# Building the bf16 identity and the attention mask on chip from fp32 inputs, with matching changes to the start-up semaphore counts

A Trainium2 kernel in raw Bass, reviewed for correctness before it was run.

## The reference

~~~python
import numpy as np
import jax
import jax.numpy as jnp
def _softmax(x, axis=-1):
    return jax.nn.softmax(x, axis=axis)
def _gelu(x):
    return jax.nn.gelu(x, approximate=True)
def _silu(x):
    return jax.nn.silu(x)
def _sigmoid(x):
    return jax.nn.sigmoid(x)
def _layernorm(x, axis=-1, eps=1e-05):
    m = jnp.mean(x, axis=axis, keepdims=True)
    v = jnp.var(x, axis=axis, keepdims=True)
    return (x - m) / jnp.sqrt(v + eps)
def _scatter_add(tgt, idx, src, axis=0):
    return tgt.at[idx].add(src)
def _segment_sum(src, seg, n):
    return jax.ops.segment_sum(src, seg, n)
kernel_name = 'mk_recurrent_d1_jaxref_r8_aba9d5'
def setup_inputs(seed: int=0):
    np.random.seed(seed)
    _w = jnp.asarray
    def _L0_attn_setup():
        import jax, jax.numpy as jnp
        import numpy as np
        DIM = 128
        HEADS = 16
        DIM_HEAD = DIM // HEADS
        LATENT = DIM // 4
        SCALE = DIM_HEAD ** (-0.5)
        key = jax.random.key(seed)
        ks = jax.random.split(key, 8)
        B, S = (2, 256)
        init = lambda k, shape, fan_in: jax.random.normal(k, shape, jnp.float32) * fan_in ** (-0.5)
        return {'x': jax.random.normal(ks[0], (B, S, DIM), jnp.float32), 'Wq': init(ks[1], (DIM, DIM), DIM), 'bq': jnp.zeros((DIM,), jnp.float32), 'Wl': init(ks[2], (DIM, LATENT), DIM), 'bl': jnp.zeros((LATENT,), jnp.float32), 'Wk': init(ks[3], (LATENT, DIM), LATENT), 'bk': jnp.zeros((DIM,), jnp.float32), 'Wv': init(ks[4], (LATENT, DIM), LATENT), 'bv': jnp.zeros((DIM,), jnp.float32), 'Wo': init(ks[5], (DIM, DIM), DIM), 'bo': jnp.zeros((DIM,), jnp.float32)}
    _L0_attn_in = _L0_attn_setup()
    def _L0_ffn_setup():
        import jax, jax.numpy as jnp
        import numpy as np
        DIM = 128
        DEPTH = 6
        HEADS = 16
        DIM_HEAD = 64
        WINDOW = 32
        INNER = HEADS * DIM_HEAD
        DIM_INNER = int(DIM * 4 * 2 / 3)
        QK_SCALE = 8.0
        def shift_tokens(t):
            a, s = jnp.split(t, 2, -1)
            s = jnp.pad(s, ((0, 0), (1, 0), (0, 0)))[:, :-1]
            return jnp.concatenate([a, s], -1)
        def l2norm(t):
            return t / jnp.maximum(jnp.linalg.norm(t, axis=-1, keepdims=True), 1e-12)
        def rotate_half(x):
            x1, x2 = jnp.split(x, 2, -1)
            return jnp.concatenate([-x2, x1], -1)
        def rotary_tables(n):
            half = jnp.arange(0, DIM_HEAD, 2, dtype=jnp.float32)
            inv_freq = 1.0 / 10000.0 ** (half / DIM_HEAD)
            t = jnp.arange(n, dtype=jnp.float32)
            freqs = t[:, None] * inv_freq[None, :]
            freqs = jnp.concatenate([freqs, freqs], -1)
            base_scale = (half + 0.4 * DIM_HEAD) / (1.4 * DIM_HEAD)
            power = (t - n // 2) / (WINDOW // 2)
            scale = base_scale[None, :] ** power[:, None]
            scale = jnp.concatenate([scale, scale], -1)
            return (freqs, scale)
        def local_attention(q, k, v):
            b, h, n, d = q.shape
            w = WINDOW
            nw = n // w
            bq = q.reshape(b, h, nw, w, d)
            bk = k.reshape(b, h, nw, w, d)
            bv = v.reshape(b, h, nw, w, d)
            def look(t):
                p = jnp.pad(t, ((0, 0), (0, 0), (1, 0), (0, 0), (0, 0)))
                return jnp.concatenate([p[:, :, :nw], p[:, :, 1:]], axis=3)
            bk2, bv2 = (look(bk), look(bv))
            seq = jnp.arange(n).reshape(nw, w)
            seq_p = jnp.pad(seq, ((1, 0), (0, 0)), constant_values=-1)
            jt = jnp.concatenate([seq_p[:nw], seq_p[1:]], axis=1)
            it = seq[:, :, None]
            jb = jt[:, None, :]
            mask = (it < jb) | (it > jb + w) | (jb == -1)
            sim = jnp.einsum('bhwie,bhwje->bhwij', bq, bk2) * QK_SCALE
            sim = jnp.where(mask, -jnp.finfo(sim.dtype).max, sim)
            attn = jax.nn.softmax(sim, -1)
            out = jnp.einsum('bhwij,bhwje->bhwie', attn, bv2)
            return out.reshape(b, h, n, d)
        def attn_layer(x, Wqkv, qs, ksc, Wo):
            b, n, _ = x.shape
            qkv = x @ Wqkv
            q, k, v = jnp.split(qkv, 3, -1)
            sh = lambda t: t.reshape(b, n, HEADS, DIM_HEAD).transpose(0, 2, 1, 3)
            q, k, v = (sh(q), sh(k), sh(v))
            q = l2norm(q) * qs
            k = l2norm(k) * ksc
            freqs, scale = rotary_tables(n)
            cos, sin = (jnp.cos(freqs), jnp.sin(freqs))
            q = q * cos * scale + rotate_half(q) * sin * scale
            inv = 1.0 / scale
            k = k * cos * inv + rotate_half(k) * sin * inv
            out = local_attention(q, k, v)
            out = out.transpose(0, 2, 1, 3).reshape(b, n, INNER)
            return out @ Wo
        def ffn_layer(x, g, bln, W1, b1, W2, b2):
            mu = x.mean(-1, keepdims=True)
            var = ((x - mu) ** 2).mean(-1, keepdims=True)
            xn = (x - mu) / jnp.sqrt(var + 1e-05) * g + bln
            hg = xn @ W1 + b1
            a, gate = jnp.split(hg, 2, -1)
            return a * jax.nn.gelu(gate, approximate=False) @ W2 + b2
        key = jax.random.key(seed)
        ks = jax.random.split(key, 8)
        B, N = (2, 256)
        init = lambda k, shape: jax.random.normal(k, shape, jnp.float32) * 0.02
        return {'x': jax.random.normal(ks[0], (B, N, DIM), jnp.float32), 'Wqkv': init(ks[1], (DEPTH, DIM, 3 * INNER)), 'q_scale': jnp.ones((DEPTH, DIM_HEAD), jnp.float32), 'k_scale': jnp.ones((DEPTH, DIM_HEAD), jnp.float32), 'Wo': init(ks[2], (DEPTH, INNER, DIM)), 'ln_g': jnp.ones((DEPTH, DIM), jnp.float32), 'ln_b': jnp.zeros((DEPTH, DIM), jnp.float32), 'W1': init(ks[3], (DEPTH, DIM, 2 * DIM_INNER)), 'b1': jnp.zeros((DEPTH, 2 * DIM_INNER), jnp.float32), 'W2': init(ks[4], (DEPTH, DIM_INNER, DIM)), 'b2': jnp.zeros((DEPTH, DIM), jnp.float32)}
    _L0_ffn_in = _L0_ffn_setup()
    _d = {'L0_attn_x': _L0_attn_in['x'], 'L0_attn_Wq': _L0_attn_in['Wq'], 'L0_attn_bq': _L0_attn_in['bq'], 'L0_attn_Wl': _L0_attn_in['Wl'], 'L0_attn_bl': _L0_attn_in['bl'], 'L0_attn_Wk': _L0_attn_in['Wk'], 'L0_attn_bk': _L0_attn_in['bk'], 'L0_attn_Wv': _L0_attn_in['Wv'], 'L0_attn_bv': _L0_attn_in['bv'], 'L0_attn_Wo': _L0_attn_in['Wo'], 'L0_attn_bo': _L0_attn_in['bo'], 'L0_ffn_Wqkv': _L0_ffn_in['Wqkv'], 'L0_ffn_q_scale': _L0_ffn_in['q_scale'], 'L0_ffn_k_scale': _L0_ffn_in['k_scale'], 'L0_ffn_Wo': _L0_ffn_in['Wo'], 'L0_ffn_ln_g': _L0_ffn_in['ln_g'], 'L0_ffn_ln_b': _L0_ffn_in['ln_b'], 'L0_ffn_W1': _L0_ffn_in['W1'], 'L0_ffn_b1': _L0_ffn_in['b1'], 'L0_ffn_W2': _L0_ffn_in['W2'], 'L0_ffn_b2': _L0_ffn_in['b2']}
    _x0 = _d['L0_attn_x']
    _d['L0_attn_x'] = jax.random.normal(jax.random.fold_in(jax.random.key(seed), 1), (4, 512, 128), dtype=_x0.dtype)
    del _x0
    return _d
def reference(L0_attn_x, L0_attn_Wq, L0_attn_bq, L0_attn_Wl, L0_attn_bl, L0_attn_Wk, L0_attn_bk, L0_attn_Wv, L0_attn_bv, L0_attn_Wo, L0_attn_bo, L0_ffn_Wqkv, L0_ffn_q_scale, L0_ffn_k_scale, L0_ffn_Wo, L0_ffn_ln_g, L0_ffn_ln_b, L0_ffn_W1, L0_ffn_b1, L0_ffn_W2, L0_ffn_b2):
    def _L0_attn_ref(x, Wq, bq, Wl, bl, Wk, bk, Wv, bv, Wo, bo):
        import jax, jax.numpy as jnp
        import numpy as np
        DIM = 128
        HEADS = 16
        DIM_HEAD = DIM // HEADS
        LATENT = DIM // 4
        SCALE = DIM_HEAD ** (-0.5)
        B, S, D = x.shape
        H, Dh = (HEADS, DIM_HEAD)
        q = (x @ Wq + bq).reshape(B, S, H, Dh)
        latent = x @ Wl + bl
        k = (latent @ Wk + bk).reshape(B, S, H, Dh)
        v = (latent @ Wv + bv).reshape(B, S, H, Dh)
        scores = jnp.einsum('bihd,bjhd->bhij', q, k) * SCALE
        attn = jax.nn.softmax(scores, axis=-1)
        out = jnp.einsum('bhij,bjhd->bihd', attn, v).reshape(B, S, D)
        out = out @ Wo + bo
        return out
    def _L0_ffn_ref(x, Wqkv, q_scale, k_scale, Wo, ln_g, ln_b, W1, b1, W2, b2):
        import jax, jax.numpy as jnp
        import numpy as np
        DIM = 128
        DEPTH = 6
        HEADS = 16
        DIM_HEAD = 64
        WINDOW = 32
        INNER = HEADS * DIM_HEAD
        DIM_INNER = int(DIM * 4 * 2 / 3)
        QK_SCALE = 8.0
        def shift_tokens(t):
            a, s = jnp.split(t, 2, -1)
            s = jnp.pad(s, ((0, 0), (1, 0), (0, 0)))[:, :-1]
            return jnp.concatenate([a, s], -1)
        def l2norm(t):
            return t / jnp.maximum(jnp.linalg.norm(t, axis=-1, keepdims=True), 1e-12)
        def rotate_half(x):
            x1, x2 = jnp.split(x, 2, -1)
            return jnp.concatenate([-x2, x1], -1)
        def rotary_tables(n):
            half = jnp.arange(0, DIM_HEAD, 2, dtype=jnp.float32)
            inv_freq = 1.0 / 10000.0 ** (half / DIM_HEAD)
            t = jnp.arange(n, dtype=jnp.float32)
            freqs = t[:, None] * inv_freq[None, :]
            freqs = jnp.concatenate([freqs, freqs], -1)
            base_scale = (half + 0.4 * DIM_HEAD) / (1.4 * DIM_HEAD)
            power = (t - n // 2) / (WINDOW // 2)
            scale = base_scale[None, :] ** power[:, None]
            scale = jnp.concatenate([scale, scale], -1)
            return (freqs, scale)
        def local_attention(q, k, v):
            b, h, n, d = q.shape
            w = WINDOW
            nw = n // w
            bq = q.reshape(b, h, nw, w, d)
            bk = k.reshape(b, h, nw, w, d)
            bv = v.reshape(b, h, nw, w, d)
            def look(t):
                p = jnp.pad(t, ((0, 0), (0, 0), (1, 0), (0, 0), (0, 0)))
                return jnp.concatenate([p[:, :, :nw], p[:, :, 1:]], axis=3)
            bk2, bv2 = (look(bk), look(bv))
            seq = jnp.arange(n).reshape(nw, w)
            seq_p = jnp.pad(seq, ((1, 0), (0, 0)), constant_values=-1)
            jt = jnp.concatenate([seq_p[:nw], seq_p[1:]], axis=1)
            it = seq[:, :, None]
            jb = jt[:, None, :]
            mask = (it < jb) | (it > jb + w) | (jb == -1)
            sim = jnp.einsum('bhwie,bhwje->bhwij', bq, bk2) * QK_SCALE
            sim = jnp.where(mask, -jnp.finfo(sim.dtype).max, sim)
            attn = jax.nn.softmax(sim, -1)
            out = jnp.einsum('bhwij,bhwje->bhwie', attn, bv2)
            return out.reshape(b, h, n, d)
        def attn_layer(x, Wqkv, qs, ksc, Wo):
            b, n, _ = x.shape
            qkv = x @ Wqkv
            q, k, v = jnp.split(qkv, 3, -1)
            sh = lambda t: t.reshape(b, n, HEADS, DIM_HEAD).transpose(0, 2, 1, 3)
            q, k, v = (sh(q), sh(k), sh(v))
            q = l2norm(q) * qs
            k = l2norm(k) * ksc
            freqs, scale = rotary_tables(n)
            cos, sin = (jnp.cos(freqs), jnp.sin(freqs))
            q = q * cos * scale + rotate_half(q) * sin * scale
            inv = 1.0 / scale
            k = k * cos * inv + rotate_half(k) * sin * inv
            out = local_attention(q, k, v)
            out = out.transpose(0, 2, 1, 3).reshape(b, n, INNER)
            return out @ Wo
        def ffn_layer(x, g, bln, W1, b1, W2, b2):
            mu = x.mean(-1, keepdims=True)
            var = ((x - mu) ** 2).mean(-1, keepdims=True)
            xn = (x - mu) / jnp.sqrt(var + 1e-05) * g + bln
            hg = xn @ W1 + b1
            a, gate = jnp.split(hg, 2, -1)
            return a * jax.nn.gelu(gate, approximate=False) @ W2 + b2
        for i in range(DEPTH):
            x = attn_layer(shift_tokens(x), Wqkv[i], q_scale[i], k_scale[i], Wo[i]) + x
            x = ffn_layer(shift_tokens(x), ln_g[i], ln_b[i], W1[i], b1[i], W2[i], b2[i]) + x
        return x
    x = L0_attn_x
    xn = _layernorm(x, axis=-1)
    s = _L0_attn_ref(xn, L0_attn_Wq, L0_attn_bq, L0_attn_Wl, L0_attn_bl, L0_attn_Wk, L0_attn_bk, L0_attn_Wv, L0_attn_bv, L0_attn_Wo, L0_attn_bo)
    g = _silu(_L0_ffn_ref(xn, L0_ffn_Wqkv, L0_ffn_q_scale, L0_ffn_k_scale, L0_ffn_Wo, L0_ffn_ln_g, L0_ffn_ln_b, L0_ffn_W1, L0_ffn_b1, L0_ffn_W2, L0_ffn_b2))
    x = x + s * g
    return x
_drawn_inputs = setup_inputs
def setup_inputs(seed=0):
    import zlib
    import numpy as np
    out = dict(_drawn_inputs(seed))
    spreads = {'L0_attn_bq': (0.0, 0.8),
     'L0_attn_bl': (0.0, 0.1),
     'L0_attn_bk': (0.0, 2.0),
     'L0_attn_bv': (0.0, 0.1),
     'L0_attn_bo': (0.0, 0.1),
     'L0_ffn_q_scale': (1.0, 0.6),
     'L0_ffn_k_scale': (1.0, 0.6),
     'L0_ffn_ln_g': (1.0, 0.6),
     'L0_ffn_ln_b': (0.0, 0.8),
     'L0_ffn_b1': (0.0, 0.8),
     'L0_ffn_b2': (0.0, 0.398)}
    factors = {'L0_ffn_Wqkv': 3.111, 'L0_ffn_Wo': 3.14, 'L0_ffn_W1': 8.0, 'L0_ffn_W2': 8.0}
    for name, (base, spread) in spreads.items():
        noise = np.random.default_rng([zlib.crc32(name.encode()), seed]).standard_normal(out[name].shape)
        drawn = base * np.exp(spread * noise) if base else spread * noise
        out[name] = jnp.asarray(drawn.astype(out[name].dtype))
    for name, factor in factors.items():
        out[name] = (out[name] * factor).astype(out[name].dtype)
    return out
~~~

## The kernel before

This version passed the check below.

Parts that the change does not touch are left out, as marked.

~~~python
import concourse.bass as bass
from concourse import mybir
from contextlib import ExitStack
import numpy as np
B, S, D = 4, 512, 128
T = B * S
NT = T // 128
H = 16
DH = D // H
LAT = D // 4
DEPTH = 6
HD = 64
INNER = H * HD
PAIRS = INNER // 128
W = 32
NW = S // W
HID = int(D * 4 * 2 / 3)
HT = HID // 128
TAIL = HID - HT * 128
HN = HT + 1
NU = B * HN
NPAR = 5 + 2 * HN
NEG = -1e30
def gated_stack_kernel(nc, x, wq0, wl0, wk0, wv0, vec0, wog0, qkv, wo, par, w1, w2,
                       rot, mask, const, constb, out):
    f32, bf16 = mybir.dt.float32, mybir.dt.bfloat16
    ALU, ACT, AX = mybir.AluOpType, mybir.ActivationFunctionType, mybir.AxisListType
    ds = bass.ds
    ctx = ExitStack()
    with ctx:
        def sb(name, shape, dt=f32):
            return ctx.enter_context(nc.sbuf_tensor(name, shape, dt))
        def sem(name):
            return ctx.enter_context(nc.semaphore(name))
        x_tok = sb("x_tok", [128, NT, D])
        xT = sb("xT", [128, T])
        sT = sb("sT", [128, T])
        xs = sb("xs", [128, B, S])
        rot_sb = sb("rot_sb", [128, 4, S])
        mask_sb = sb("mask_sb", [128, 1024], bf16)
        const_sb = sb("const_sb", [128, 608])
        identb = sb("identb", [128, 128], bf16)
        ident = const_sb[:, 0:128]
        centre = const_sb[:, 128:256]
        pickrow = const_sb[:, 256:384]
        pickden = const_sb[:, 384:512]
        headsum = const_sb[:, 512:576].rearrange("p (a m) -> p a m", a=2)
        mean128 = const_sb[:, 576:608]
        slab = sb("slab", [128, 3, 128])
        wo_sb = sb("wo_sb", [128, 128])
        par_all = sb("par_all", [128, DEPTH * NPAR])
        par_sb = sb("par_sb", [128, NPAR])
        w1_sb = sb("w1_sb", [128, 2 * HID])
        w2_sb = sb("w2_sb", [128, HN, 128])
        big = sb("big", [128, 15 * T])
        def region(n, k=1):
            return big[:, n * T:(n + k) * T]
        qE, kE, uq, uk, xsw, qr, kr, sqq, sqk, M, P, oT = (region(n) for n in range(12))
        V = [region(12).rearrange("p (w c) -> p w c", c=128), region(13).rearrange("p (w c) -> p w c", c=128)]
        xsw = xsw.rearrange("p (w c) -> p w c", c=128)
        Mv = M.rearrange("p (h w c) -> p h w c", h=2, c=64)
        Pv = P.rearrange("p (h w c) -> p h w c", h=2, c=64)
        rq_row = sb("rq_row", [128, 2, NW + 1, W])
        mx_row = sb("mx_row", [128, 2, NW + 1, W])
        dn_row = sb("dn_row", [128, 2, NW + 1, W])
        ss_t = sb("ss_t", [128, NW, 32])
        rn = sb("rn", [128, 4, NW])
        SKEW = NW + 2
        red = sb("red", [128, 2, 2 * SKEW])
        rsum = sb("rsum", [128, 2, 2 * SKEW])
        rk8 = sb("rk8", [128, 2, NW])
        mx = sb("mx", [128, 2, NW])
        dn = sb("dn", [128, 2, NW])
        rd = sb("rd", [128, 2, NW])
        half = sb("half", [128, 64])
        xc, xsq, xn = region(0), region(1), region(2)
        gel = region(4).rearrange("p (s t) -> p s t", s=4)
        hid = region(7, 2)[:, 0:2 * HN * 512].rearrange("p (a j t) -> p a j t", a=2, j=HN)
        var_sb, rstd_sb = region(10)[:, 0:512], region(10)[:, 512:1024]
        x_n = region(10).rearrange("p (n d) -> p n d", d=D)
        gate, fin = region(0), region(1)
        qst = region(0, 2).bitcast(bf16).rearrange("p (h t) -> p h t", h=H)
        kst = region(2, 2).bitcast(bf16).rearrange("p (h t) -> p h t", h=H)
        PT = region(4, 8).rearrange("p (a c k t) -> p a c k t", a=2, c=4, k=4)
        V32 = region(12).rearrange("p (k h c) -> p k h c", k=4, c=32)
        l0 = region(13, 2)
        qf, kf, raw, rden = (l0[:, 512 * n:512 * n + 512] for n in range(4))
        onorm = region(14).rearrange("p (g t) -> p g t", g=4)
        pieces = sb("pieces", [128, 2, 3, 512], bf16)
        latA = sb("latA", [64, 512])
        mx0 = sb("mx0", [128, H, 4])
        mneg = sb("mneg", [128, 4, H])
        mpc = sb("mpc", [128, 4, 3, H], bf16)
        mrows = sb("mrows", [48, 512], bf16)
        st6 = sb("st6", [128, NT, 6])
        mv = sb("mv", [128, NT, 2])
        rstd0 = sb("rstd0", [128, NT])
        wl0_sb = sb("wl0_sb", [128, LAT])
        wk0_sb = sb("wk0_sb", [LAT, 128])
        wv0_sb = sb("wv0_sb", [LAT + 1, 128])
        vec0_sb = sb("vec0_sb", [128, 4])
        wog_sb = sb("wog_sb", [128, 4, 128])
        wq0_sb = sb("wq0_sb", [128, 128])
        scratch = nc.dram_tensor("piece_scratch", [2, 3, 128, 512], bf16, kind="Internal").ap()
        X = ctx.enter_context(nc.psum_tensor("X", [128, 2048], f32))
        Y = ctx.enter_context(nc.psum_tensor("Y", [128, 2048], f32))
        def pairs(t, h):
            a = t[:, h]
            return bass.AP(a.tensor, a.offset, [list(a.ap[0]), [W, NW], [1, 2 * W]])
        def bank(t, n, k=1):
            return t[:, 512 * n:512 * (n + k)]
        ld_x, ld_c, ld_w0 = [sem(f"ld_x{q}") for q in range(4)], sem("ld_c"), sem("ld_w0")
        init_v, init_p = sem("init_v"), sem("init_p")
        i_var, i_rstd, i_xn, i_tr, i_xT = (sem(n) for n in ("i_var", "i_rstd", "i_xn", "i_tr", "i_xT"))
        dv = sem("dv")
        a_q, a_lat, a_latA, a_kv, a_pc, a_v = (sem(n) for n in ("a_q", "a_lat", "a_latA", "a_kv", "a_pc", "a_v"))
        a_scr, a_st, a_s, a_mx, a_mp, a_mt, a_mr, a_mrow = (
            sem(n) for n in ("a_scr", "a_st", "a_s", "a_mx", "a_mp", "a_mt", "a_mr", "a_mrow"))
        a_sT, a_exp, a_pv, a_raw, a_den, a_rec, a_on, a_acc, a_out = (
            sem(n) for n in ("a_sT", "a_exp", "a_pv", "a_raw", "a_den", "a_rec", "a_on", "a_acc", "a_out"))
        ld_qkv, ld_wo = sem("ld_qkv"), sem("ld_wo")
        xs_ok, xsw_ok, par_ok = sem("xs_ok"), sem("xsw_ok"), sem("par_ok")
        p_mm, p_ev = sem("p_mm"), sem("p_ev")
        v_mm, v_ev = sem("v_mm"), sem("v_ev")
        ss_mm, ss_tr, rn_ok, rq_ok, m_ok = (sem(n) for n in ("ss_mm", "ss_tr", "rn_ok", "rq_ok", "m_ok"))
        u_ok, c_ok, sh_ok, r_ok = (sem(n) for n in ("u_ok", "c_ok", "sh_ok", "r_ok"))
        s_mm, s_rd, s_sub, e_ok, d_ok, pn_ok = (sem(n) for n in ("s_mm", "s_rd", "s_sub", "e_ok", "d_ok", "pn_ok"))
        o_mm, o_ev, y_mm, y_add = (sem(n) for n in ("o_mm", "o_ev", "y_mm", "y_add"))
        ld_w = sem("ld_w")
        c_mm, c_ev, var_mm, var_ev, rs_ok, rb_mm, t_ok, xn_ok = (
            sem(n) for n in ("c_mm", "c_ev", "var_mm", "var_ev", "rs_ok", "rb_mm", "t_ok", "xn_ok"))
        h_mm, g_ok, h_ok, z_mm, z_add = (sem(n) for n in ("h_mm", "g_ok", "h_ok", "z_mm", "z_add"))
        f_g, f_p, f_tr, f_o, st = (sem(n) for n in ("f_g", "f_p", "f_tr", "f_o", "st"))
        sm, lo, po = sem("sm"), sem("lo"), sem("po")
        passed = sem("passed")
        block = ctx.enter_context(nc.Block())
        def stand(eng):
            eng.sem_inc(passed, 1)
        @block.sync
        def _(sp):
            xv = x.rearrange("(n p) d -> p n d", p=128)
            for q in range(4):
                sp.dma_start(x_tok[:, 4 * q:4 * q + 4, :], xv[:, 4 * q:4 * q + 4, :]).then_inc(ld_x[q], 16)
            sp.dma_start(const_sb[:], const).then_inc(ld_c, 16)
            sp.dma_start(identb[:], constb).then_inc(ld_c, 16)
            for dst, src in ((wq0_sb, wq0), (wl0_sb, wl0), (wk0_sb, wk0), (wv0_sb, wv0), (vec0_sb, vec0)):
                sp.dma_start(dst[:], src).then_inc(ld_w0, 16)
            sp.dma_start(wog_sb[:], wog0.rearrange("p (g m) -> p g m", g=4)).then_inc(ld_w0, 16)
            sp.dma_start(rot_sb[:], rot.rearrange("p (a t) -> p a t", a=4)).then_inc(ld_c, 16)
            sp.dma_start(mask_sb[:], mask).then_inc(ld_c, 16)
            sp.dma_start(par_all[:], par).then_inc(ld_c, 16)
            sp.dma_start(slab[:], qkv[0]).then_inc(ld_qkv, 16)
            sp.dma_start(wo_sb[:], wo[0]).then_inc(ld_wo, 16)
            sp.dma_start(w1_sb[:], w1[0]).then_inc(ld_w, 16)
            sp.dma_start(w2_sb[:, 0:HT, :], w2[0, 0:HT * 128].rearrange("(j p) n -> p j n", p=128)).then_inc(ld_w, 16)
            sp.dma_start(w2_sb[0:TAIL, HT, :], w2[0, HT * 128:HID]).then_inc(ld_w, 16)
            sp.wait_ge(init_p, 6)
            with sp.Fori(0, B) as b:
                for t in range(2):
                    sp.wait_ge(a_pc, 2 * b + 1 + t)
                    sp.dma_start(scratch[t].rearrange("c p t -> p c t"), pieces[:, t]).then_inc(a_scr, 16)
                sp.wait_ge(a_scr, 32 * b + 32)
                stand(sp)
                sp.wait_ge(a_sT, 32 * b + 1)
                for c in range(3):
                    for p in range(3):
                        sp.dma_start(qst[24 * p + 8 * c:24 * p + 8 * c + 8, :, :],
                                     scratch[0, p].rearrange("(r h) t -> r h t", h=H)).then_inc(a_st, 16)
                for c in range(3):
                    sp.dma_start(kst[24 * c:24 * c + 24, :, :],
                                 scratch[1].rearrange("c (r h) t -> (c r) h t", h=H)).then_inc(a_st, 16)
                sp.wait_ge(a_mr, b + 1)
                for p in range(3):
                    sp.dma_start(qst[96 + p:97 + p, :, :], mrows[16 * p:16 * p + 16, :]).then_inc(a_mrow, 16)
            def next_pair(it):
                sp.wait_ge(v_mm, 4 * it + 4)
                stand(sp)
                sp.dma_start(slab[:], qkv[it + 1]).then_inc(ld_qkv, 16)
                sp.wait_ge(y_mm, 4 * it + 4)
                stand(sp)
                sp.dma_start(wo_sb[:], wo[it + 1]).then_inc(ld_wo, 16)
            with sp.Fori(0, DEPTH - 1) as L:
                with sp.Fori(0, PAIRS) as hp:
                    next_pair(L * PAIRS + hp)
                sp.wait_ge(z_mm, 4 * L + 4)
                stand(sp)
                sp.dma_start(w1_sb[:], w1[L + 1]).then_inc(ld_w, 16)
                sp.dma_start(w2_sb[:, 0:HT, :],
                             w2[L + 1, 0:HT * 128].rearrange("(j p) n -> p j n", p=128)).then_inc(ld_w, 16)
                sp.dma_start(w2_sb[0:TAIL, HT, :], w2[L + 1, HT * 128:HID]).then_inc(ld_w, 16)
            with sp.Fori(0, PAIRS - 1) as hp:
                next_pair((DEPTH - 1) * PAIRS + hp)
            ov = out.rearrange("(n p) d -> p n d", p=128)
            for q in range(4):
                sp.wait_ge(f_o, q + 1)
                sp.dma_start(ov[:, 4 * q:4 * q + 4, :], x_tok[:, 4 * q:4 * q + 4, :]).then_inc(st, 16)
            sp.wait_ge(st, 64)
        @block.tensor
        def _(pe):
            def mm(o, l, r, start=True, stop=True, **k):
                return pe.matmul(o, l, r, start=start, stop=stop, **k)
            pe.wait_ge(ld_c, 80)
            for n in range(NT):
                pe.wait_ge(i_xn, n + 1)
                pe.transpose(Y[:, n * 128:n * 128 + 128], x_n[:, n, :], ident).then_inc(i_tr, 1)
            pe.wait_ge(ld_w0, 96)
            pe.wait_ge(i_xT, 4)
            pe.sem_inc(a_sT, 1)
            pe.sem_inc(s_mm, 2)
            pe.sem_inc(o_mm, 1)
            with pe.Fori(0, B) as b:
                xb = xT[:, ds(b * S, S)]
                pe.wait_ge(a_out, b + 1)
                mm(bank(Y, 0), wq0_sb[:], xb).then_inc(a_q, 1)
                mm(bank(Y, 1)[0:LAT], wl0_sb[:], xb).then_inc(a_lat, 1)
                pe.wait_ge(a_latA, b + 1)
                mm(bank(Y, 2), wk0_sb[:], latA[0:LAT, :])
                for k in range(4):
                    i = mm(bank(Y, 3)[:, 128 * k:128 * k + 128], latA[0:LAT + 1, 128 * k:128 * k + 128], wv0_sb[:])
                i.then_inc(a_kv, 1)
                pe.wait_ge(a_v, b + 1)
                pe.wait_ge(a_st, 192 * b + 192)
                for h in range(H):
                    if h >= 2:
                        pe.wait_ge(a_mx, 16 * b + h - 1)
                    for q in range(4):
                        i = mm(bank((X, Y)[h % 2], q), qst[0:72, h, 128 * q:128 * q + 128], kst[0:72, h, :])
                    i.then_inc(a_s, 1)
                pe.wait_ge(a_mp, b + 1)
                stand(pe)
                for q in range(4):
                    i = pe.transpose(bank(X, 0).bitcast(bf16)[0:48, 128 * q:128 * q + 128],
                                     mpc[:, q].rearrange("p c h -> p (c h)"), identb[:])
                i.then_inc(a_mt, 1)
                pe.wait_ge(a_mr, b + 1)
                pe.wait_ge(a_mrow, 48 * b + 48)
                ring = (bank(X, 0, 2), bank(X, 2, 2), bank(Y, 0, 2))
# ... lines 238 to 297 left out
            def scores(it):
                pe.wait_ge(o_ev, 4 * it + 4)
                for n in range(4):
                    mm(bank(X, n), identb[:], mask_sb[:, 512 * (n % 2):512 * (n % 2) + 512])
                pe.wait_ge(r_ok, 2 * it + 2)
                stand(pe)
# ... lines 304 to 399 left out
            for n in range(NT):
                pe.wait_ge(f_p, n // 4 + 1)
                i = pe.transpose(X[:, 128 * n:128 * n + 128], fin[:, 128 * n:128 * n + 128], ident)
                if n % 4 == 3:
                    i.then_inc(f_tr, 1)
        @block.scalar
        def _(act):
            def copy(o, i):
                return act.activation(o, i, ACT.Copy)
            act.sem_inc(o_ev, 4)
            act.sem_inc(a_out, 1)
# ... lines 411 to 471 left out
                copy(xs[0:64, :, :], xT[0:64].rearrange("p (b t) -> p b t", b=B)).then_inc(xs_ok, 1)
                for b in range(B):
                    act.wait_ge(c_mm, 4 * L + b + 1)
                    act.activation(xsq[:, S * b:S * b + S], bank(Y, b), ACT.Square)
                    act.activation(xc[:, S * b:S * b + S], bank(Y, b), ACT.Identity,
                                   scale=par_sb[:, 2:3]).then_inc(c_ev, 1)
                for b in range(B):
                    act.wait_ge(t_ok, 4 * L + b + 1)
                    act.activation(xn[:, S * b:S * b + S], xn[:, S * b:S * b + S], ACT.Identity,
                                   bias=par_sb[:, 3:4]).then_inc(xn_ok, 1)
                slots = (bank(X, 0, 2), bank(X, 2, 2), bank(Y, 0, 2))
                for n in range(NU):
                    j = n % HN
                    act.wait_ge(h_mm, NU * L + n + 1)
                    if n >= 4:
                        act.wait_ge(h_ok, NU * L + n - 3)
                    m = 128 if j < HT else TAIL
                    act.activation(gel[0:m, n % 4, :], slots[n % 3][0:m, 512:1024], ACT.Gelu,
                                   bias=par_sb[0:m, 5 + HN + j:6 + HN + j]).then_inc(g_ok, 1)
            for b in range(B):
                if b == 0:
                    act.wait_ge(z_add, 4 * DEPTH + 4)
                act.activation(gate[:, S * b:S * b + S], xT[:, S * b:S * b + S], ACT.Silu).then_inc(f_g, 1)
        @block.vector
        def _(v):
            steps = [0]
            def link(ins, s, base):
                steps[0] += 1
                ins.then_inc(s, 1)
                v.wait_ge(s, base + steps[0])
            def bcast(a, n):
                return a.unsqueeze(2).broadcast_to([128, a.shape[1], n])
            v.sem_inc(y_add, 8)
            v.sem_inc(z_add, 4)
            v.memset(half[:], -0.5).then_inc(init_v, 1)
            v.memset(red[:], NEG).then_inc(init_v, 1)
            v.memset(rsum[:], 0.0).then_inc(init_v, 1)
            v.memset(mx_row[:], 0.0).then_inc(init_v, 1)
            v.memset(dn_row[:], 1.0).then_inc(init_v, 1)
            v.memset(rq_row[:], 1.0).then_inc(init_v, 1)
            for n in range(NT):
                if n % 4 == 0:
                    v.wait_ge(ld_x[n // 4], 16)
                v.bn_stats(st6[:, n, :], x_tok[:, n, :]).then_inc(i_var, 1)
            for n in range(NT):
                v.wait_ge(i_var, n + 1)
                v.bn_aggr(mv[:, n, :], st6[:, n, :]).then_inc(dv, 1)
            v.wait_ge(i_rstd, 1)
            for n in range(NT):
                v.tensor_scalar(x_n[:, n, :], x_tok[:, n, :], mv[:, n, 0:1], rstd0[:, n:n + 1],
                                ALU.subtract, ALU.mult).then_inc(i_xn, 1)
            v.wait_ge(ld_w0, 96)
            with v.Fori(0, B) as b:
                steps[0] = 0
                base = 17 * b
                def split(t, src):
                    for c in range(3):
                        link(v.tensor_copy(pieces[:, t, c, :], src), lo, base)
                        if c < 2:
                            link(v.tensor_tensor(src, src, pieces[:, t, c, :], ALU.subtract), lo, base)
                v.wait_ge(a_q, b + 1)
                link(v.tensor_scalar(qf, bank(Y, 0), vec0_sb[:, 0:1], float(DH) ** -0.5, ALU.add, ALU.mult), lo, base)
                split(0, qf)
                v.sem_inc(a_pc, 1)
                v.wait_ge(a_kv, b + 1)
                link(v.tensor_scalar(kf, bank(Y, 2), vec0_sb[:, 1:2], None, ALU.add), lo, base)
                split(1, kf)
                v.sem_inc(a_pc, 1)
                v.tensor_copy(V32[:, :, :, 0:DH], bank(Y, 3).rearrange("p (k h c) -> p k h c", k=4, c=DH)).then_inc(a_v, 1)
                for h in range(H):
                    v.wait_ge(a_s, 16 * b + h + 1)
# ... lines 543 to 584 left out
            def skew(t, h):
                return t[:, h, :].rearrange("p (s k) -> p k s", s=2)[:, 0:NW, :]
            SWAP = [(i + 16) % 32 for i in range(32)]
            def cos_part(it, t):
                v.wait_ge(p_ev, 8 * it + 4 * t + 4)
                v.wait_ge(s_mm, 2 * it + 2)
                v.tensor_tensor((qr, kr)[t].rearrange("p (b t) -> p b t", b=B),
                                (qE, kE)[t].rearrange("p (b t) -> p b t", b=B),
                                rot_sb[:, 2 * t:2 * t + 1, :].broadcast_to([128, B, S]), ALU.mult).then_inc(c_ok, 1)
            def sin_part(it, t):
                v.wait_ge(u_ok, 2 * it + t + 1)
                stand(v)
                v.stream_shuffle((uq, uk)[t], (uq, uk)[t], SWAP).then_inc(sh_ok, 1)
            def norms(it):
                v.wait_ge(ss_mm, it + 1)
                v.transpose(ss_t[:].rearrange("p w c -> p (w c)"), bank(Y, 0)).then_inc(ss_tr, 1)
                v.wait_ge(rn_ok, it + 1)
                for h in range(2):
                    v.transpose(rq_row[:, h, 0:NW, :], bcast(rn[:, h, :], 32)).then_inc(rq_ok, 1)
            def add_y(it):
                for n, b in enumerate((1, 2, 3, 0)):
                    v.wait_ge(y_mm, 4 * it + n + 1)
                    v.wait_ge(y_add, 4 * it + n + 5)
                    v.tensor_tensor(xT[:, S * b:S * b + S], bank(Y, b), xT[:, S * b:S * b + S], ALU.add).then_inc(y_add, 1)
            def step(it):
                steps[0] = 0
                softmax_top(it, 0)
                softmax_top(it, 1)
                softmax_sums(it, 0)
                cos_part(it + 1, 0)
                softmax_sums(it, 1)
                sin_part(it + 1, 0)
                cos_part(it + 1, 1)
                sin_part(it + 1, 1)
                norms(it + 1)
                add_y(it)
                assert steps[0] == 12
            v.wait_ge(ld_c, 80)
            v.wait_ge(init_p, 6)
            v.wait_ge(i_xT, 4)
            v.wait_ge(a_out, B + 1)
            x4 = xT[:, :].rearrange("p (b t) -> p b t", b=B)
            with v.Fori(0, DEPTH) as L:
                v.wait_ge(z_add, 4 * L + 4)
                v.tensor_copy(par_sb[:], par_all[:, ds(L * NPAR, NPAR)]).then_inc(par_ok, 1)
                v.tensor_copy(xs[64:128, :, 1:S], x4[64:128, :, 0:S - 1]).then_inc(xs_ok, 1)
                v.wait_ge(xs_ok, 4 * L + 2)
                v.tensor_copy(xsw.rearrange("p w (b l) -> p w b l", b=B),
                              xs[:].rearrange("p b (w l) -> p w b l", w=NW)).then_inc(xsw_ok, 1)
                cos_part(L * PAIRS, 0)
                sin_part(L * PAIRS, 0)
                cos_part(L * PAIRS, 1)
                sin_part(L * PAIRS, 1)
                norms(L * PAIRS)
                with v.Fori(0, PAIRS // 2 - 1) as j:
                    for k in range(2):
                        step(L * PAIRS + j * 2 + k)
                step(L * PAIRS + PAIRS - 2)
                steps[0] = 0
                it = L * PAIRS + PAIRS - 1
                softmax_top(it, 0)
                softmax_top(it, 1)
                softmax_sums(it, 0)
                softmax_sums(it, 1)
                add_y(it)
                v.wait_ge(y_add, 4 * PAIRS * L + 4 * PAIRS + 8)
                v.tensor_copy(xs[64:128, :, 1:S], x4[64:128, :, 0:S - 1]).then_inc(xs_ok, 1)
                v.wait_ge(var_mm, L + 1)
                v.tensor_scalar(var_sb, bank(X, 0), 1e-5, None, ALU.add).then_inc(var_ev, 1)
                for b in range(B):
                    v.wait_ge(rb_mm, 4 * L + b + 1)
                    v.tensor_tensor(xn[:, S * b:S * b + S], bank(Y, b), xc[:, S * b:S * b + S], ALU.mult).then_inc(t_ok, 1)
                slots = (bank(X, 0, 2), bank(X, 2, 2), bank(Y, 0, 2))
                def add_z(b):
                    v.wait_ge(z_mm, 4 * L + b + 1)
                    v.scalar_tensor_tensor(xT[:, S * b:S * b + S], bank(Y, 2 + b % 2), par_sb[:, 4:5],
                                           xT[:, S * b:S * b + S], ALU.add, ALU.add).then_inc(z_add, 1)
                for b in range(B):
                    for j in range(HN):
                        n = HN * b + j
                        v.wait_ge(g_ok, NU * L + n + 1)
                        if j == 0 and b >= 2:
                            v.wait_ge(z_mm, 4 * L + b - 1)
                        m = 128 if j < HT else TAIL
                        v.scalar_tensor_tensor(hid[0:m, b % 2, j, :], slots[n % 3][0:m, 0:512], par_sb[0:m, 5 + j:6 + j],
                                               gel[0:m, n % 4, :], ALU.add, ALU.mult).then_inc(h_ok, 1)
                        if j == HN - 1 and b:
                            add_z(b - 1)
                add_z(B - 1)
            for b in range(B):
                v.wait_ge(f_g, b + 1)
                v.tensor_tensor(fin[:, S * b:S * b + S], sT[:, S * b:S * b + S], gate[:, S * b:S * b + S], ALU.mult).then_inc(f_p, 1)
            for q in range(4):
                v.wait_ge(f_tr, q + 1)
                v.tensor_tensor(x_tok[:, 4 * q:4 * q + 4, :], bank(X, q).rearrange("p (n d) -> p n d", d=D),
                                x_tok[:, 4 * q:4 * q + 4, :], ALU.add).then_inc(f_o, 1)
        @block.gpsimd
        def _(pool):
            pool.memset(qst[64:96, :, :], 0.0).then_inc(init_p, 1)
            pool.wait_ge(init_p, 1)
            pool.memset(kst[64:96, :, :], 0.0).then_inc(init_p, 1)
            pool.wait_ge(init_p, 2)
            pool.memset(kst[96:99, :, :], 1.0).then_inc(init_p, 1)
            pool.wait_ge(init_p, 3)
            pool.memset(V32[:, :, :, DH:32], 1.0).then_inc(init_p, 1)
            pool.wait_ge(init_p, 4)
            pool.memset(latA[32:64, :], 1.0).then_inc(init_p, 1)
            pool.wait_ge(init_p, 5)
            pool.memset(xs[64:128, :, 0:1], 0.0).then_inc(init_p, 1)
            pool.wait_ge(init_p, 6)
            pool.wait_ge(init_v, 6)
            pool.wait_ge(dv, NT)
            pool.tensor_scalar(rstd0[:], mv[:, :, 1], 1e-5, None, ALU.add).then_inc(po, 1)
            pool.wait_ge(po, 1)
            pool.tensor_tensor(rstd0[:], rstd0[:], half[:, 0:NT], ALU.pow).then_inc(i_rstd, 1)
            with pool.Fori(0, B) as b:
                for g in range(4):
                    pool.wait_ge(a_rec, 4 * b + g + 1)
                    pool.tensor_tensor(onorm[:, g, :], raw, rden, ALU.mult).then_inc(a_on, 1)
            def sin_part(it, t):
                pool.wait_ge(p_ev, 8 * it + 4 * t + 4)
                pool.tensor_tensor((uq, uk)[t].rearrange("p (b t) -> p b t", b=B),
                                   (qE, kE)[t].rearrange("p (b t) -> p b t", b=B),
                                   rot_sb[:, 2 * t + 1:2 * t + 2, :].broadcast_to([128, B, S]), ALU.mult).then_inc(u_ok, 1)
            def join(it, t):
                pool.wait_ge(c_ok, 2 * it + t + 1)
                pool.wait_ge(sh_ok, 2 * it + t + 1)
                pool.tensor_tensor((qr, kr)[t], (qr, kr)[t], (uq, uk)[t], ALU.add).then_inc(r_ok, 1)
            def norms(it):
                pool.wait_ge(ss_tr, it + 1)
                stand(pool)
                pool.tensor_scalar(rn[:], ss_t[:, :, 0:4].rearrange("p w c -> p c w"), 1e-24, None, ALU.max).then_inc(po, 1)
                pool.wait_ge(po, 2 * it + 2)
                pool.tensor_tensor(rn[:], rn[:], half[:].rearrange("p (c w) -> p c w", c=4), ALU.pow).then_inc(rn_ok, 1)
                pool.wait_ge(rn_ok, it + 1)
                stand(pool)
                pool.tensor_scalar(rk8[:], rn[:, 2:4, :], 8.0, None, ALU.mult).then_inc(po, 1)
                pool.wait_ge(po, 2 * it + 3)
                for h in range(2):
                    pool.wait_ge(rq_ok, 2 * it + h + 1)
                    pool.tensor_tensor(Mv[:, h], rk8[:, h, :].unsqueeze(2).broadcast_to([128, NW, 64]),
                                       pairs(rq_row, h), ALU.mult).then_inc(m_ok, 1)
            def normalise(it, h):
                pool.wait_ge(d_ok, 2 * it + h + 1)
                pool.tensor_tensor(Pv[:, h], Pv[:, h], pairs(dn_row, h), ALU.mult).then_inc(pn_ok, 1)
            def step(it):
                normalise(it, 0)
                sin_part(it + 1, 0)
                normalise(it, 1)
                join(it + 1, 0)
                sin_part(it + 1, 1)
                join(it + 1, 1)
                norms(it + 1)
            with pool.Fori(0, DEPTH) as L:
                for t in range(2):
                    sin_part(L * PAIRS, t)
                    join(L * PAIRS, t)
                norms(L * PAIRS)
                with pool.Fori(0, PAIRS // 2 - 1) as j:
                    for k in range(2):
                        step(L * PAIRS + j * 2 + k)
                step(L * PAIRS + PAIRS - 2)
                it = L * PAIRS + PAIRS - 1
                normalise(it, 0)
                normalise(it, 1)
                pool.wait_ge(var_ev, L + 1)
                pool.tensor_tensor(rstd_sb, var_sb, half[:, 0:1].broadcast_to([128, 512]), ALU.pow).then_inc(rs_ok, 1)
def _constants():
    import ml_dtypes
    f = np.float32
    half = np.arange(0, HD, 2, dtype=f)
    inv = (1.0 / f(10000.0) ** (half / f(HD))).astype(f)
    t = np.arange(S, dtype=f)
    fr = (t[:, None] * inv[None, :]).astype(f)
    base = ((half + f(0.4 * HD)) / f(1.4 * HD)).astype(f)
    sc = (base[None, :] ** ((t - f(S // 2)) / f(W // 2))[:, None]).astype(f)
    cos, sin = np.cos(fr), np.sin(fr)
    e = np.arange(16)
    idx = np.concatenate([np.concatenate([16 * g + e, 16 * g + e]) for g in range(2)])
    sign = np.concatenate([np.concatenate([np.ones(16), -np.ones(16)]) for g in range(2)])
    idx, sign = np.tile(idx, 2), np.tile(sign, 2).astype(f)
    rot = []
    for s in (sc, (1.0 / sc).astype(f)):
        rot.append((cos * s)[:, idx].T)
        rot.append((sin * s)[:, idx].T * sign[:, None])
    rot = np.concatenate(rot, axis=1).astype(f)
    j, i = np.arange(W)[:, None], np.arange(W)[None, :]
    own = np.where(j <= i, 0.0, NEG)
    nxt = np.where(j >= i, 0.0, NEG)
    m = np.tile(np.concatenate([own, nxt], axis=1), (1, NW))
    m[:, -W:] = NEG
    mask = np.tile(m, (4, 1)).astype(ml_dtypes.bfloat16)
    const = np.zeros((128, 608), f)
    const[:, 0:128] = np.eye(128)
    const[:, 128:256] = np.eye(128) - 1.0 / 128
    for q in range(4):
        const[32 * q, 256:384] = 1.0
        const[32 * q + DH, 384 + 32 * q:384 + 32 * q + 32] = 1.0
    for a in range(2):
        for h in range(2):
            const[64 * h:64 * h + 64, 512 + 32 * a + 2 * a + h] = 1.0
    const[:, 576:608] = 1.0 / 128
    return rot, mask, const, np.eye(128).astype(ml_dtypes.bfloat16)
def _layout(i):
    f = np.float32
    g = {k: np.asarray(v) for k, v in i.items()}
    rh = lambda a: np.ascontiguousarray(a.reshape(-1, H, DH).transpose(0, 2, 1).reshape(-1, D))
    vec = np.zeros((128, 4), f)
    vec[:, 0], vec[:, 1] = rh(g["L0_attn_bq"][None])[0], rh(g["L0_attn_bk"][None])[0]
    vec[:, 2], vec[:LAT, 3] = g["L0_attn_bo"], g["L0_attn_bl"]
    wog = np.zeros((128, 4, 128), f)
    for h in range(H):
        wog[32 * (h % 4):32 * (h % 4) + DH, h // 4] = g["L0_attn_Wo"][DH * h:DH * h + DH]
    e = np.arange(16)
    order = np.concatenate([np.concatenate([16 * q + e, 32 + 16 * q + e]) for q in range(2)])
    cols = np.concatenate([order, HD + order])
    w = g["L0_ffn_Wqkv"].reshape(DEPTH, D, 3, PAIRS, 128).transpose(0, 3, 1, 2, 4).copy()
    w[..., 0:2, :] = w[..., 0:2, :][..., cols]
    par = np.zeros((DEPTH, 128, NPAR), f)
    par[:, :, 0] = np.tile(g["L0_ffn_q_scale"][:, order], (1, 2))
    par[:, :, 1] = np.tile(g["L0_ffn_k_scale"][:, order], (1, 2))
    par[:, :, 2], par[:, :, 3], par[:, :, 4] = g["L0_ffn_ln_g"], g["L0_ffn_ln_b"], g["L0_ffn_b2"]
    for p, first in ((5, 0), (5 + HN, HID)):
        b = g["L0_ffn_b1"][:, first:first + HID]
        par[:, :, p:p + HT] = b[:, :HT * 128].reshape(DEPTH, HT, 128).transpose(0, 2, 1)
        par[:, :TAIL, p + HT] = b[:, HT * 128:]
    rot, mask, const, eye = _constants()
    return dict(
        x=g["L0_attn_x"].reshape(T, D), wq0=rh(g["L0_attn_Wq"]), wl0=g["L0_attn_Wl"], wk0=rh(g["L0_attn_Wk"]),
        wv0=np.concatenate([g["L0_attn_Wv"], g["L0_attn_bv"][None]]), vec0=vec, wog0=wog.reshape(128, 512),
        qkv=w.reshape(DEPTH * PAIRS, D, 3, 128), wo=g["L0_ffn_Wo"].reshape(DEPTH * PAIRS, 128, D),
        par=par.transpose(1, 0, 2).reshape(128, DEPTH * NPAR), w1=g["L0_ffn_W1"], w2=g["L0_ffn_W2"],
        rot=rot, mask=mask, const=const, constb=eye)
def kernel(**inputs):
    import concourse.bacc as bacc
    from concourse.bass_utils import run_bass_kernel_spmd
    nc = bacc.Bacc("TRN2", target_bir_lowering=False, num_devices=1)
    arrays = {k: np.ascontiguousarray(a) for k, a in _layout(inputs).items()}
    args = {k: nc.dram_tensor(k, a.shape, mybir.dt.from_np(a.dtype), kind="ExternalInput").ap() for k, a in arrays.items()}
    out = nc.dram_tensor("out", (T, D), mybir.dt.float32, kind="ExternalOutput").ap()
    gated_stack_kernel(nc, **args, out=out)
    r = run_bass_kernel_spmd(nc, [arrays], core_ids=[0])
    return r.results[0]["out"].reshape(B, S, D)
~~~

## The change

The kernel should no longer take any bf16 array from the host. The host passes the mask as fp32 and drops the separate bf16 identity. At start-up the mask lands in a part of `big` that is still idle, and VectorE casts it into `mask_sb` and casts the identity block of `const_sb` into `identb`. The load and initialisation waits are renumbered to fit one DMA fewer and two VectorE increments more.

~~~diff
--- before.py
+++ after.py
@@ -21,9 +21,9 @@
 NU = B * HN
 NPAR = 5 + 2 * HN
 NEG = -1e30
 def gated_stack_kernel(nc, x, wq0, wl0, wk0, wv0, vec0, wog0, qkv, wo, par, w1, w2,
-                       rot, mask, const, constb, out):
+                       rot, mask, const, out):
     f32, bf16 = mybir.dt.float32, mybir.dt.bfloat16
     ALU, ACT, AX = mybir.AluOpType, mybir.ActivationFunctionType, mybir.AxisListType
     ds = bass.ds
     ctx = ExitStack()
@@ -78,8 +78,9 @@
         hid = region(7, 2)[:, 0:2 * HN * 512].rearrange("p (a j t) -> p a j t", a=2, j=HN)
         var_sb, rstd_sb = region(10)[:, 0:512], region(10)[:, 512:1024]
         x_n = region(10).rearrange("p (n d) -> p n d", d=D)
         gate, fin = region(0), region(1)
+        mask_f = region(11)[:, 0:1024]
         qst = region(0, 2).bitcast(bf16).rearrange("p (h t) -> p h t", h=H)
         kst = region(2, 2).bitcast(bf16).rearrange("p (h t) -> p h t", h=H)
         PT = region(4, 8).rearrange("p (a c k t) -> p a c k t", a=2, c=4, k=4)
         V32 = region(12).rearrange("p (k h c) -> p k h c", k=4, c=32)
@@ -141,14 +142,13 @@
             xv = x.rearrange("(n p) d -> p n d", p=128)
             for q in range(4):
                 sp.dma_start(x_tok[:, 4 * q:4 * q + 4, :], xv[:, 4 * q:4 * q + 4, :]).then_inc(ld_x[q], 16)
             sp.dma_start(const_sb[:], const).then_inc(ld_c, 16)
-            sp.dma_start(identb[:], constb).then_inc(ld_c, 16)
             for dst, src in ((wq0_sb, wq0), (wl0_sb, wl0), (wk0_sb, wk0), (wv0_sb, wv0), (vec0_sb, vec0)):
                 sp.dma_start(dst[:], src).then_inc(ld_w0, 16)
             sp.dma_start(wog_sb[:], wog0.rearrange("p (g m) -> p g m", g=4)).then_inc(ld_w0, 16)
             sp.dma_start(rot_sb[:], rot.rearrange("p (a t) -> p a t", a=4)).then_inc(ld_c, 16)
-            sp.dma_start(mask_sb[:], mask).then_inc(ld_c, 16)
+            sp.dma_start(mask_f, mask).then_inc(ld_c, 16)
             sp.dma_start(par_all[:], par).then_inc(ld_c, 16)
             sp.dma_start(slab[:], qkv[0]).then_inc(ld_qkv, 16)
             sp.dma_start(wo_sb[:], wo[0]).then_inc(ld_wo, 16)
             sp.dma_start(w1_sb[:], w1[0]).then_inc(ld_w, 16)
@@ -198,9 +198,10 @@
         @block.tensor
         def _(pe):
             def mm(o, l, r, start=True, stop=True, **k):
                 return pe.matmul(o, l, r, start=start, stop=stop, **k)
-            pe.wait_ge(ld_c, 80)
+            pe.wait_ge(ld_c, 64)
+            pe.wait_ge(init_v, 8)
             for n in range(NT):
                 pe.wait_ge(i_xn, n + 1)
                 pe.transpose(Y[:, n * 128:n * 128 + 128], x_n[:, n, :], ident).then_inc(i_tr, 1)
             pe.wait_ge(ld_w0, 96)
@@ -503,8 +504,11 @@
                 return a.unsqueeze(2).broadcast_to([128, a.shape[1], n])
             v.sem_inc(y_add, 8)
             v.sem_inc(z_add, 4)
             v.memset(half[:], -0.5).then_inc(init_v, 1)
+            v.wait_ge(ld_c, 64)
+            v.tensor_copy(identb[:], ident).then_inc(init_v, 1)
+            v.tensor_copy(mask_sb[:], mask_f).then_inc(init_v, 1)
             v.memset(red[:], NEG).then_inc(init_v, 1)
             v.memset(rsum[:], 0.0).then_inc(init_v, 1)
             v.memset(mx_row[:], 0.0).then_inc(init_v, 1)
             v.memset(dn_row[:], 1.0).then_inc(init_v, 1)
@@ -618,9 +622,9 @@
                 sin_part(it + 1, 1)
                 norms(it + 1)
                 add_y(it)
                 assert steps[0] == 12
-            v.wait_ge(ld_c, 80)
+            v.wait_ge(ld_c, 64)
             v.wait_ge(init_p, 6)
             v.wait_ge(i_xT, 4)
             v.wait_ge(a_out, B + 1)
             x4 = xT[:, :].rearrange("p (b t) -> p b t", b=B)
@@ -691,9 +695,9 @@
             pool.memset(latA[32:64, :], 1.0).then_inc(init_p, 1)
             pool.wait_ge(init_p, 5)
             pool.memset(xs[64:128, :, 0:1], 0.0).then_inc(init_p, 1)
             pool.wait_ge(init_p, 6)
-            pool.wait_ge(init_v, 6)
+            pool.wait_ge(init_v, 8)
             pool.wait_ge(dv, NT)
             pool.tensor_scalar(rstd0[:], mv[:, :, 1], 1e-5, None, ALU.add).then_inc(po, 1)
             pool.wait_ge(po, 1)
             pool.tensor_tensor(rstd0[:], rstd0[:], half[:, 0:NT], ALU.pow).then_inc(i_rstd, 1)
@@ -749,9 +753,8 @@
                 normalise(it, 1)
                 pool.wait_ge(var_ev, L + 1)
                 pool.tensor_tensor(rstd_sb, var_sb, half[:, 0:1].broadcast_to([128, 512]), ALU.pow).then_inc(rs_ok, 1)
 def _constants():
-    import ml_dtypes
     f = np.float32
     half = np.arange(0, HD, 2, dtype=f)
     inv = (1.0 / f(10000.0) ** (half / f(HD))).astype(f)
     t = np.arange(S, dtype=f)
@@ -772,9 +775,9 @@
     own = np.where(j <= i, 0.0, NEG)
     nxt = np.where(j >= i, 0.0, NEG)
     m = np.tile(np.concatenate([own, nxt], axis=1), (1, NW))
     m[:, -W:] = NEG
-    mask = np.tile(m, (4, 1)).astype(ml_dtypes.bfloat16)
+    mask = np.tile(m, (4, 1)).astype(f)
     const = np.zeros((128, 608), f)
     const[:, 0:128] = np.eye(128)
     const[:, 128:256] = np.eye(128) - 1.0 / 128
     for q in range(4):
@@ -783,9 +786,9 @@
     for a in range(2):
         for h in range(2):
             const[64 * h:64 * h + 64, 512 + 32 * a + 2 * a + h] = 1.0
     const[:, 576:608] = 1.0 / 128
-    return rot, mask, const, np.eye(128).astype(ml_dtypes.bfloat16)
+    return rot, mask, const
 def _layout(i):
     f = np.float32
     g = {k: np.asarray(v) for k, v in i.items()}
     rh = lambda a: np.ascontiguousarray(a.reshape(-1, H, DH).transpose(0, 2, 1).reshape(-1, D))
@@ -807,15 +810,15 @@
     for p, first in ((5, 0), (5 + HN, HID)):
         b = g["L0_ffn_b1"][:, first:first + HID]
         par[:, :, p:p + HT] = b[:, :HT * 128].reshape(DEPTH, HT, 128).transpose(0, 2, 1)
         par[:, :TAIL, p + HT] = b[:, HT * 128:]
-    rot, mask, const, eye = _constants()
+    rot, mask, const = _constants()
     return dict(
         x=g["L0_attn_x"].reshape(T, D), wq0=rh(g["L0_attn_Wq"]), wl0=g["L0_attn_Wl"], wk0=rh(g["L0_attn_Wk"]),
         wv0=np.concatenate([g["L0_attn_Wv"], g["L0_attn_bv"][None]]), vec0=vec, wog0=wog.reshape(128, 512),
         qkv=w.reshape(DEPTH * PAIRS, D, 3, 128), wo=g["L0_ffn_Wo"].reshape(DEPTH * PAIRS, 128, D),
         par=par.transpose(1, 0, 2).reshape(128, DEPTH * NPAR), w1=g["L0_ffn_W1"], w2=g["L0_ffn_W2"],
-        rot=rot, mask=mask, const=const, constb=eye)
+        rot=rot, mask=mask, const=const)
 def kernel(**inputs):
     import concourse.bacc as bacc
     from concourse.bass_utils import run_bass_kernel_spmd
     nc = bacc.Bacc("TRN2", target_bir_lowering=False, num_devices=1)
~~~

## The check

The check is the build for the chip, then a run in the instruction-level simulator with its race detector on. The run must end, and the outputs must be finite and agree with the reference within bounds. The ways it can end:

A. it passes
B. a data race: two accesses to the same memory (SBUF, PSUM or DRAM) that nothing orders, a PSUM bank conflict among them
C. a semaphore race: a wait that different increments can meet, or an increment or clear that is not ordered with a wait and can change what the wait sees
D. deadlock or hang: instructions wait on each other for ever, whether the build finds the cycle, the simulator stops, or the run times out
E. NaN or inf turns up in an output or on the way
F. wrong values: finite, but they differ from the reference by more than the check allows
G. a read of memory that was never written or still holds another tile's data, or an access out of bounds
H. the build refuses the kernel: no space, an operand or instruction that the hardware rules do not allow, or a check of the builder such as low-precision accumulation
I. the chip stops the program with an error

## The review, before the run

**Load counts.** `ld_c` used to collect five DMAs (const, constb, rot, mask, par), which gives 80. The `constb` DMA is gone, so const, rot, mask_f and par give 4 × 16 = 64. The visible waits are the one in TensorE, the new one in VectorE and the later one in VectorE, and all three now ask for 64. Each asks for the full total, so completions arriving out of order cannot satisfy a wait early.

**Init counts.** VectorE increments `init_v` for half, identb, mask_sb, red, rsum, mx_row, dn_row and rq_row, which is eight. GpSimd waits for 8 and TensorE has a new `pe.wait_ge(init_v, 8)`. Both are totals from a single engine, so no subset of increments can meet them.

**Start-up cycle.** VectorE now stops at `v.wait_ge(ld_c, 64)` before most memsets. The sync engine issues all `ld_c` DMAs before its first wait, `sp.wait_ge(init_p, 6)`, so the loads depend on nothing. TensorE waits for `init_v`, and VectorE reaches 8 without needing TensorE or GpSimd. GpSimd's `init_p` memsets come before its `init_v` wait. `i_rstd` follows `init_v` and `dv`, and VectorE issues both of those before it waits for `i_rstd`. There is no cycle.

**Staging buffer.** `mask_f` is columns 0 to 1023 of region 11, which it shares with `oT` and the last eighth of `PT` (regions 4 to 11).
- Early users are elsewhere: `x_n` is exactly region 10 (16 × 128 = 2048), `qst`/`kst` cover regions 0 to 3, and the `V32` memset is in region 12. No visible start-up instruction writes region 11 while the DMA or the cast is active.
- The next writers are the exponentials into `PT` in the first attention, and later the `oT` evacuation. They depend on score matmuls, which TensorE issues after `init_v` reaches 8, so the cast has finished reading. The write-after-read is ordered through TensorE.

**identb.** It is written by `v.tensor_copy(identb[:], ident)` after `ld_c` is complete. Its visible readers are the `mpc` transposes and the mask matmuls in `scores`. Both run on TensorE after the new `init_v` wait, which replaces the ordering that `ld_c` used to give.

**mask_sb.** It has the same producer engine and the same wait. Its reader is `mm(bank(X, n), identb[:], mask_sb[...])`, well after start-up.

**Other start-up tiles.** GpSimd reads `half` after `init_v` 8. VectorE's later writes to `rq_row`, `mx_row` and the rest follow `i_rstd`, which GpSimd issues after that wait. The old ordering survives the renumbering.

**Shapes and dtypes.** The host mask is a 32 × 64 block tiled to 128 × 1024 and now fp32, which matches `mask_f`. `ident` is 128 × 128. VectorE computes in fp32 and writes bf16 to SBUF, as `pieces` already does. No PSUM write rule or DMA cast is involved.

**Numerics.** 0 and 1 are exact. −1e30 is within bf16 range, and any rounding of it still masks completely. No infinity arises.

**Host side.** `constb` leaves the signature and the dictionary together, and the tuple returned by `_constants` is unpacked with three names. `ml_dtypes` was used only for the two casts that were removed. No new SBUF is allocated.

**Least trust.** The left-out ScalarE start-up lines deserve the least. An unchanged wait for `ld_c` 80 there would hang, and an old `init_v` 6 would be met before `dn_row` and `rq_row` are set. ScalarE's visible work takes its parameters through `par_sb`, which VectorE copies. `const_sb`, `rot_sb` and the mask are read by other engines in the visible code. Nothing visible gives ScalarE a reason for either wait.

Chances: A 92%, B 2%, C 1%, D 2%, E 0.5%, F 1%, G 0.5%, H 1%, I 0%.

Forecast: A

## The result

The version passed the check.

## Which parts matter

Each of these was run through the same check:

- the change without its part at lines 202 to 507 (from `pe.wait_ge(ld_c, 80)`) of the kernel before: deadlocked ("DeadlockException: Deadlock detected! / simulate(): machine quiescent with 21 timeline(s) still parked — deadlock: /   core 0 I-218: parked on SemWait { wait: SyncWait { sync_type: semaphore, id: 104, ant_name: Some("ld_c"), wait_mode: sem_ge_imm, wait_value: Some(80), wait_reg: None }, receive_overhead_ns: 12 }")
- the change without its part at lines 622 to 695 (from `v.wait_ge(ld_c, 80)`) of the kernel before: deadlocked ("DeadlockException: Deadlock detected! / simulate(): machine quiescent with 6 timeline(s) still parked — deadlock: /   core 0 I-135: parked on SemWait { wait: SyncWait { sync_type: semaphore, id: 144, ant_name: Some("v_mm"), wait_mode: sem_ge_reg, wait_value: None, wait_reg: Some("SP_tmp_132") }, receive_overhead_ns: 0 }")

## Why

**The load count.** Removing the `constb` DMA leaves const, rot, `mask_f` and par on `ld_c`, which is 4 × 16 = 64. All visible waits now ask for 64. Each wait asks for the full total, so it is met only when all four transfers have finished, in whatever order they finish.

A stale count is the small slip here, and both runs with a part left out show what it costs.

- **Lines 202 to 507 left out.** This restores `pe.wait_ge(ld_c, 80)` and drops the VectorE casts. The printed waiter is parked on `ld_c` with `wait_value: Some(80)`. The whole change passes, so TensorE's restored line is the only remaining wait for 80. No instruction holds it up: the missing 16 were the removed DMA's. This run also leaves `init_v` at six increments while GpSimd asks for 8, so it does not test the count on `ld_c` alone.
- **Lines 622 to 695 left out.** This restores VectorE's second `v.wait_ge(ld_c, 80)` and GpSimd's `pool.wait_ge(init_v, 6)`. The printed waiter is an `SP_tmp` register wait on `v_mm`, which is `sp.wait_ge(v_mm, 4 * it + 4)` in `next_pair`. In code order that line follows the sync engine's attention loop. VectorE's wait for 80 follows its own attention loop and stands before `with v.Fori(0, DEPTH) as L:`. VectorE never enters its layer loop, so `xsw_ok` and `c_ok` never rise. TensorE's `v_mm` increments then do not arrive, and SP waits. The TensorE lines in the middle of this chain are left out above.

**The initialisation count.** VectorE increments `init_v` for half, `identb`, `mask_sb`, red, rsum, `mx_row`, `dn_row` and `rq_row`, which is eight. With the old value 6, GpSimd's own wait would be met after `mx_row`, before the last two memsets are counted. Whether that alone fails the check was not run.

**The source of the casts.** `v.wait_ge(ld_c, 64)` stands directly before `v.tensor_copy(identb[:], ident)`. Without it the casts could read `const_sb` and region 11 before the DMAs had written them (not run). It adds no cycle: SP issues every `ld_c` DMA before its first wait, `sp.wait_ge(init_p, 6)`.

**The readers of `identb` and `mask_sb`.** `pe.wait_ge(init_v, 8)` orders both casts before TensorE's work. A second path exists: GpSimd waits for `init_v` 8, then raises `i_rstd`; VectorE waits for that and raises `i_xn`; TensorE waits for `i_xn` before its first transpose. The new TensorE wait is therefore probably not the only protection. Leaving out that wait alone was not run.

**The staging area.** `mask_f` is the first 1024 columns of region 11. `x_n` is region 10, `qst` and `kst` are regions 0 to 3, and the `V32` memset is in region 12. Region 11 is used again as the `a = 1, c = 3` block of `PT` and as `oT`. By the data flow those writes should depend on TensorE work that follows `init_v` 8. A staging place in region 10 would share bytes with `x_n`, but VectorE writes `x_n` after its wait for `i_rstd`, which follows `init_v` 8, so the casts would already be done. One in regions 0 to 3 would overlap the `qst` and `kst` memsets, which nothing visible orders with the mask DMA (not run).

**Not settled.** The two runs show that each group of renumbered lines is needed. They do not show which single line in each group is needed. The writers of `PT` and `oT` lie in lines left out.

## On a chip

The DMA page of the Trainium skill says that only a semaphore's full count shows that all the data has landed, and the code's waits for 64 ask for the full count, so this ordering should carry over. Nothing shown tells whether the chip's fp32 to bf16 cast of −1e30 gives the same bits as the simulator's, though any nearby value masks just as well. No run on a chip is shown.

## The review in hindsight

The forecast was right. The deciding step was counting both semaphores over all engines: "const, rot, mask_f and par give 4 × 16 = 64", and eight `init_v` increments against two waits for 8. The runs with a part left out confirm that the renumbered lines matter, and that an old 80 left in place hangs, which the review says would happen for an unchanged wait.

Placing `mask_f` in region 11 and comparing it with regions 0 to 3, 10 and 12 closed the other real risk. The review also said which engine carries the ordering to the later writers of that region.

One point is incomplete. It calls the new TensorE wait the one that "replaces the ordering that `ld_c` used to give". The chain through GpSimd's `init_v` wait, `i_rstd` and `i_xn` gives TensorE the same order, so the visible code holds two orderings. This does not alter the verdict.

The place it trusted least, the left-out ScalarE start-up, did no harm in the check. It holds no wait for `ld_c` 80, which could never have been met, since the run ended. Whether an old wait for `init_v` 6 stands there is not shown.

## What to carry to other kernels

When a DMA is removed from a shared semaphore, recount the increments and find the wait in every engine: both runs that kept an old 80 deadlocked. The printed waiter need not be the stale line: in one run it was SP on `v_mm`, while VectorE's wait for `ld_c` 80 stood elsewhere. When data moves from a direct load to a cast on chip, check three orders: load before cast, cast before every reader, and cast before the staging memory is used again.
